# A change to a kernel

A Trainium2 kernel in Tile. Each change is traced through the code before it is run; then its result is given, and at the end why.

## The inputs

From the reference program:

~~~python
kernel_name = 'mk_conv_attn_hybrid_d4_conv_nchw96_8ba86c'
~~~

The reference program's inputs, by name, type and shape:

~~~text
x: float32 [4, 96, 64, 64]
L0_conv_ln_g: float32 [2, 96]
L0_conv_ln_b: float32 [2, 96]
L0_conv_in_w: float32 [2, 96, 384]
L0_conv_conv_w: float32 [2, 192, 4]
L0_conv_conv_b: float32 [2, 192]
L0_conv_xproj_w: float32 [2, 192, 38]
L0_conv_dt_w: float32 [2, 6, 192]
L0_conv_dt_b: float32 [2, 192]
L0_conv_A_log: float32 [2, 192, 16]
L0_conv_Dp: float32 [2, 192]
L0_conv_out_w: float32 [2, 192, 96]
L0_conv_gp_w: float32 [96, 96]
L0_conv_gp_b: float32 [96]
L0_conv_fus_w: float32 [96, 192]
L0_conv_fus_b: float32 [96]
L0_conv_bn_g: float32 [96]
L0_conv_bn_b: float32 [96]
L1_conv_conv_w: float32 [96, 1, 7, 7]
L1_conv_conv_b: float32 [96]
L1_conv_ln_g: float32 [96]
L1_conv_ln_b: float32 [96]
L1_conv_w1: float32 [96, 384]
L1_conv_b1: float32 [384]
L1_conv_w2: float32 [384, 96]
L1_conv_b2: float32 [96]
L1_conv_layer_scale: float32 [96, 1, 1]
L2_attn_Wqkv: float32 [96, 288]
L2_attn_bqkv: float32 [288]
L2_attn_Wff: float32 [96, 96]
L2_attn_bff: float32 [96]
L2_ffn_W1: float32 [384, 96]
L2_ffn_b1: float32 [384]
L2_ffn_W2: float32 [96, 384]
L2_ffn_b2: float32 [96]
L3_attn_w1: float32 [192, 96]
L3_attn_bn1_gamma: float32 [192]
L3_attn_bn1_beta: float32 [192]
L3_attn_bn1_mean: float32 [192]
L3_attn_bn1_var: float32 [192]
L3_attn_r: float32 [192, 192]
L3_attn_i: float32 [192, 192]
L3_attn_rb: float32 [192]
L3_attn_ib: float32 [192]
L3_attn_w2: float32 [96, 192]
L3_attn_bn2_gamma: float32 [96]
L3_attn_bn2_beta: float32 [96]
L3_attn_bn2_mean: float32 [96]
L3_attn_bn2_var: float32 [96]
L3_ffn_W1: float32 [384, 96]
L3_ffn_b1: float32 [384]
L3_ffn_W2: float32 [96, 384]
L3_ffn_b2: float32 [96]
~~~

## The kernel

This version passes the check below. Parts that the changes do not touch are left out, as marked.

~~~python
from contextlib import ExitStack
import numpy as np
import concourse.bass as bass
import concourse.tile as tile
from concourse import mybir
from concourse.masks import make_identity
F32 = mybir.dt.float32
F16 = mybir.dt.float16
F8 = mybir.dt.float8e5
BF16 = mybir.dt.bfloat16
AF = mybir.ActivationFunctionType
ALU = mybir.AluOpType
PSUM = bass.MemoryType.PSUM
DRAM = bass.MemoryType.DRAM
B, C, HW, L = 4, 96, 64, 4096
NT = B * L
T = 1024
NSC = L // T
MB = 512
EPS = 1e-5
DIN, NST, DTR = 192, 16, 6
HID = 384
# ... lines 23 to 26 left out
for _name, _w in (
    [(f"{k}{i}", w) for i in range(2) for k, w in (("ln_g", 1), ("ln_b", 1))]
    + [("gp_b", 1), ("fus_b", 1), ("bn_g", 1), ("bn_b", 1)]
    + [("c_b", 1), ("c_ln_g", 1), ("c_ln_b", 1), ("c_b2", 1), ("c_ls", 1)]
    + [("bff", 1), ("f2_b2", 1), ("f3_b2", 1), ("g2", 1), ("be2", 1), ("m2", 1), ("v2", 1)]
):
    V96[_name] = (_n, _w)
    _n += _w
# ... lines 35 to 41 stand in the diff
class Net:
    def __init__(self, tc, ins, out):
        self.tc, self.nc, self.ins, self.out = tc, tc.nc, ins, out
    def v(self, name, j=0, w=1):
        a = V96[name][0] + j
        return self.vec[:, a : a + w]
    def v128(self, name, j=0, w=1):
        a = V128[name][0] + j
        return self.vec128[:, a : a + w]
    def rsqrt(self, pool, src, name):
        nc = self.nc
        p, n = src.shape
# ... lines 54 to 57 left out
    def consts(self, ctx):
        tc, nc, ins = self.tc, self.nc, self.ins
        pool = ctx.enter_context(tc.tile_pool(name="const", bufs=1))
# ... lines 61 to 69 left out
        self.ident = pool.tile([128, 128], F32, name="ident")
        make_identity(nc, self.ident)
        self.center = pool.tile([C, C], F32, name="center")
        nc.vector.tensor_scalar_add(self.center, self.ident[:C, :C], -1.0 / C)
# ... lines 74 to 76 left out
    def layer0(self, dram, scratch):
        tc, nc, ins = self.tc, self.nc, self.ins
        x_in = ins["x"]
        with ExitStack() as ctx:
# ... lines 81 to 87 stand in the diff
                t = pool.tile(shape, dtype, name=name)
                nc.sync.dma_start(t, ins[name])
                return t
            def small(rows, cols):
                return psum.tile([128, MB], F32, name="w_ps", tag="ps")[:rows, :cols]
            w_x = cp.tile([C + 1, 2, 4, DIN], F32, name="w_x")
# ... lines 94 to 107 stand in the diff
            fbias = cp.tile([C, B], F32, name="fbias")
            pooled = cp.tile([C, B * NSC], F32, name="pooled")
            with tc.tile_pool(name="l0s", bufs=1) as wk:
                in_w = load(wk, "in_w", [C, 2, HID])
                nc.scalar.activation(nega, self.v128("A", 0, 48), AF.Exp)
                nc.vector.tensor_scalar_mul(nega, nega, -1.0)
                row = load(wk, "conv_rows", [1, 2 * 4 * DIN])
                one = wk.tile([1, C + 1], F32, name="one")
                nc.vector.memset(one, 1.0)
                rows = wk.tile([C + 1, 2 * 4 * DIN], F32, name="conv_taps")
                for a in range(0, 2 * 4 * DIN, MB):
                    ps = small(C + 1, MB)
                    nc.tensor.matmul(ps, one, row[:, a : a + MB], start=True, stop=True)
                    nc.scalar.copy(rows[:, a : a + MB], ps)
                rows = rows.rearrange("p (i k d) -> p i k d", i=2, k=4)
                bias = wk.tile([C + 1, 2, DIN], F32, name="conv_bias")
                nc.sync.dma_start(bias[C:], ins["conv_bias"])
                aug = wk.tile([C, C + 1], F32, name="aug")
                for i in range(2):
                    nc.vector.tensor_scalar_mul(aug[:, :C], self.ident[:C, :C], self.v(f"ln_g{i}"))
                    nc.vector.tensor_copy(aug[:, C:], self.v(f"ln_b{i}"))
                    ps = small(C + 1, HID)
                    nc.tensor.matmul(ps, aug, in_w[:, i], start=True, stop=True)
                    for k in range(4):
# ... lines 132 to 146 stand in the diff
            n = cp.tile([C + 1, T + 3], F32, name="n")
            nc.vector.memset(n[C:], 1.0)
            dbl = cp.tile([97 + DTR, T], F32, name="dbl")
            nc.vector.memset(dbl[C:], 1.0)
            r3s = [cp.tile([C, T], BF16, name=f"r3{k}") for k in range(2)]
            for r3 in r3s:
                nc.vector.memset(r3, 0.0)
            xd = dram.tile([C, B, T], F32, name="xd")
            halves = [slice(a, a + MB) for a in range(0, T, MB)]
            AHEAD = 3
            def tile_ps(rows=C):
                return psum.tile([128, MB], F32, name="ps", tag="ps")[:rows]
            def mm(ps, w, rhs, start=True, stop=True, shift=0, **kw):
# ... lines 160 to 190 stand in the diff
                for b in range(B):
                    for s in range(NSC):
                        xt = wk.tile([128, T + 1], F32, name="gp_x", tag="hs", bufs=9)[:C, :T]
                        nc.sync.dma_start(xt, x_in[b, :, s * T : (s + 1) * T])
# ... lines 195 to 197 left out
                pool4 = cp.tile([C, B], F32, name="pool4")
# ... lines 199 to 201 left out
                gp = cp.tile([C, B], F32, name="gp")
# ... lines 203 to 205 left out
                nc.tensor.matmul(ps, fus[:, 1, :], gp, start=True, stop=True)
# ... lines 207 to 212 left out
            def first_stage(k):
                b, s, i = items[k]
                m = made[k]
                steps = {}
                def at_slot(t):
                    def keep(f):
                        steps.setdefault(t - 24, []).append(f)
                    return keep
                @at_slot(-10)
# ... lines 222 to 227 left out
                @at_slot(-6)
                def _():
                    m["ps"] = [tile_ps(), tile_ps()]
                    for at, ps in zip(halves, m["ps"]):
                        nc.tensor.matmul(ps, self.center, m["xn"][:, at], start=True, stop=True)
                @at_slot(-5)
                def _():
                    m["sq"] = wk.tile([C, T], F32, name="sq", tag="sq")
                    for at, ps in zip(halves, m["ps"]):
                        nc.scalar.activation(m["sq"][:, at], ps, AF.Square)
                        nc.scalar.copy(n[:C, 3 + at.start : 3 + at.stop], ps)
                @at_slot(-4)
                def _():
                    m["ps"] = [tile_ps(), tile_ps()]
                    for at, ps in zip(halves, m["ps"]):
                        nc.tensor.matmul(ps, self.ones, m["sq"][:, at], start=True, stop=True)
                @at_slot(-3)
# ... lines 245 to 248 left out
                @at_slot(-2)
                def _():
                    for at, ps in zip(halves, m["ps"]):
                        x = n[:C, 3 + at.start : 3 + at.stop]
# ... lines 253 to 287 stand in the diff
                        nc.scalar.copy(dbl[:nb, at], ps[:nb])
                    cd = m["cd"] = dram.tile([2 * NST, T], F32, name="cd", tag="cd", bufs=2)
                    nc.sync.dma_start(cd, dbl[: 2 * NST])
                def less(r):
                    for at, ps in zip(halves, m["ps"]):
                        nc.tensor.matmul(ps[:C], part[:, r], r3[:, at], start=False, stop=True, skip_group_check=True)
                def next_part(r):
                    rows = slice(32 * r + 32, 32 * r + 64)
# ... lines 296 to 350 stand in the diff
                for s4 in range(4):
                    nc.sync.dma_start(
                        t[32 * s4 : 32 * s4 + 32], made["cd"][row + s4 : row + s4 + 1].to_broadcast([32, T])
# ... lines 354 to 380 stand in the diff
                mm(x, sel_b[:, order[t][1], :], made[k]["r3"])
                u = psum_x.tile([128, T], F32, name="u", tag="xu")
                return x, u
            def exp(m):
                k, t = divmod(m, NTL)
                h, g, j = order[t]
                col = items[k][2] * 24 + column(t)
# ... lines 388 to 391 left out
                made[k]["da", t] = da
                nc.scalar.activation(da, made[k]["dd", h, j], AF.Exp, scale=nega[:, col : col + 1])
            def times_b(m):
                k, t = divmod(m, NTL)
                h, g, j = order[t]
                u = made[k]["u", t] = wk.tile([128, T], F32, name="up", tag="up", bufs=2)
                nc.gpsimd.tensor_mul(u, made[k]["ud", h, j], made[k]["brep", g])
            def scan(m, x, u):
                k, t = divmod(m, NTL)
                b, s, i = items[k]
                h, g, j = order[t]
                if on_pool(m):
                    u = made[k].pop(("u", t))
                else:
                    nc.vector.tensor_mul(u, made[k]["ud", h, j], x)
                hs = made[k]["hs", t] = wk.tile([128, T + 1], F32, name="hs", tag="hs", bufs=9)
                col = column(t)
                st = state[:, b, i, col : col + 1]
                nc.vector.tensor_tensor_scan(hs[:, 1:], made[k].pop(("da", t)), u, 0.0 if s == 0 else st, ALU.mult, ALU.add)
            def times_c(m):
                k, t = divmod(m, NTL)
                hs = made[k]["hs", t]
                nc.gpsimd.tensor_mul(hs[:, :T], hs[:, 1:], made[k]["crep", order[t][1]])
            def keep_state(m):
                k, t = divmod(m, NTL)
                b, s, i = items[k]
# ... lines 418 to 456 stand in the diff
                        nc.scalar.activation(o[:, at], ps, AF.Identity, bias=fbias[:, b : b + 1])
# ... lines 458 to 481 stand in the diff
                    if 1 <= m <= last:
# ... lines 483 to 512 stand in the diff
            r = self.rsqrt(cp, mv[:, 1:2], "bn_r")
            nc.vector.tensor_mul(self.osc, r, self.v("bn_g"))
            nc.vector.tensor_mul(r, mv[:, 0:1], self.osc)
            nc.vector.tensor_sub(self.osh, self.v("bn_b"), r)
    def consts2(self, wk, small):
        tc, nc, ins = self.tc, self.nc, self.ins
        pool = self.pool2
        def load(name, shape, dtype=F32):
            t = pool.tile(shape, dtype, name=name)
            nc.sync.dma_start(t, ins[name])
            return t
        self.c_w1 = load("c_w1", [C, HID])
        self.c_w2 = load("c_w2", [128, 3, C])
        self.c_b1 = pool.tile([128, 3], F32, name="c_b1s")
        ps = small(128, 4)
# ... lines 528 to 531 left out
        nc.vector.tensor_add(self.c_b1, self.v128("c_b1", 0, 3), ps[:, :3])
# ... lines 533 to 539 left out
        self.wkv = load("wkv", [C + 1, 2 * C])
        self.wqt = load("wqt", [C, C + 1])
        self.wff = load("wff", [C, C])
        self.mask = load("mask", [C, C])
        self.ffn = {}
        for k in ("f2", "f3"):
            a = wk.tile([C, HID], F32, name="w1raw", tag="raww1")
            nc.sync.dma_start(a, ins[f"{k}_w1"])
            w1 = pool.tile([C, HID], F8, name=f"{k}w1q")
            nc.vector.tensor_copy(w1, a, saturate=False)
# ... lines 550 to 555 left out
            for b, src in ((b1, self.v128(f"{k}_b1", 0, 3)), (b2, self.v(f"{k}_b2"))):
                q = wk.tile(list(b.shape), F8, name="bq", tag=f"bq{b.shape[0]}{k}")
                nc.vector.tensor_copy(q, src, saturate=False)
                nc.vector.tensor_copy(b, q)
            self.ffn[k] = (w1, w2, b1, b2)
        self.a_w1 = load("a_w1", [C + 1, NF])
        rows = wk.tile([C + 1, 4, NF], F32, name="bn1_rows")
        nc.sync.dma_start(rows, ins["bn1_rows"].partition_broadcast(C + 1))
        s1 = wk.tile([C + 1, NF], F32, name="bn1_s")
        nc.scalar.activation(s1, rows[:, 3, :], AF.Sqrt, bias=self.eps[: C + 1])
        nc.vector.reciprocal(s1, s1)
        nc.vector.tensor_mul(s1, s1, rows[:, 0, :])
        nc.vector.tensor_mul(self.a_w1[:C], self.a_w1[:C], s1[:C])
        shift = wk.tile([C + 1, NF], F32, name="bn1_b")
        nc.vector.tensor_mul(shift, s1, rows[:, 2, :])
        nc.vector.tensor_sub(self.a_w1[C:], rows[C:, 1, :], shift[C:])
# ... lines 572 to 590 left out
    def layer1(self, scratch, t):
# ... lines 592 to 595 left out
        with ExitStack() as ctx:
# ... lines 597 to 599 left out
            with (
                tc.manual_schedule(engines=engines),
                tc.tile_pool(name="l1a", bufs=1) as wk,
                tc.tile_pool(name="l1ap", bufs=1, space=PSUM) as psum,
            ):
                for at in (slice(0, 2), slice(NR + 2, NR + 4)):
                    nc.gpsimd.memset(xt[:, :, :, at], 0.0)
                def tokens(b, s):
# ... lines 608 to 635 left out
                def load(g):
                    w = wk.tile([128, GC, 4, 128], F32, name="band", tag="band", bufs=3)
                    nc.sync.dma_start(w, ins["band"][g])
                    return w
# ... lines 640 to 669 left out
            psum = ctx.enter_context(tc.tile_pool(name="l1p", bufs=1, space=PSUM))
            acc, sq, xc, g = {}, {}, {}, {}
# ... lines 672 to 678 left out
            def centered(i):
# ... lines 680 to 683 left out
                xc[i] = wk.tile([C, MB], F32, name="xc", tag="xc", bufs=9)
# ... lines 685 to 699 left out
            def out(i):
                ps = psum.tile([C, MB], F32, name="m_ps", tag="m")
                for m in range(3):
                    nc.tensor.matmul(ps, self.c_w2[:, m, :], g[i][:, m, :], start=m == 0, stop=m == 2)
                g.pop(i)
                td = t[:, i * MB : (i + 1) * MB]
                nc.vector.scalar_tensor_tensor(td, ps, self.c_b2, td, ALU.add, ALU.add)
# ... lines 707 to 727 left out
    def norm_steps(self, t, wk, psum):
        nc = self.nc
        xc, sq, rs = {}, {}, {}
        def center(i):
            a = i * MB % NT
            xc[i] = psum.tile([C, MB], F32, name="xc_ps", tag="xc", bufs=3)
# ... lines 734 to 745 left out
    def layer2(self, t, h3):
# ... lines 747 to 750 left out
        with ExitStack() as ctx:
            wk = ctx.enter_context(tc.tile_pool(name="l2w", bufs=1))
            psum = ctx.enter_context(tc.tile_pool(name="l2p", bufs=1, space=PSUM))
# ... lines 754 to 758 left out
            hs = []
# ... lines 760 to 808 left out
            def out(i):
                ps = psum.tile([C, MB], F32, name="o_ps", tag="o")
                nc.tensor.matmul(ps, g[i // NB], block(i), start=True, stop=True)
                td = t[:, i * MB : (i + 1) * MB]
                nc.vector.scalar_tensor_tensor(td, ps, self.v("bff"), td, ALU.add, ALU.add)
# ... lines 814 to 846 left out
    def ffn_steps(self, k, t, wk, psum, tags, out=None):
        nc = self.nc
        w1, w2, b1, b2 = self.ffn[k]
# ... lines 850 to 879 left out
    def qffn(self, t, k, out):
# ... lines 881 to 883 left out
        with ExitStack() as ctx:
            wk = ctx.enter_context(tc.tile_pool(name=f"{k}w", bufs=2))
            psum = ctx.enter_context(tc.tile_pool(name=f"{k}p", bufs=1, space=PSUM))
# ... lines 887 to 901 left out
    def fourier(self, dram, t, h):
# ... lines 903 to 906 left out
        its = [(u, g) for u in range(len(units)) for g in range(0, CG, G)]
        with ExitStack() as ctx:
# ... lines 909 to 930 left out
            def norm(b):
# ... lines 932 to 934 left out
                order = steps[:1]
# ... lines 936 to 938 left out
            def w1(b, n):
# ... lines 940 to 1034 left out
            def over_k1(u, n, kept):
# ... lines 1036 to 1041 left out
                nc.scalar.copy(kept[u, n], ps.rearrange("p n a -> p (n a)"))
# ... lines 1043 to 1053 left out
            with tc.manual_schedule(engines=engines):
                for n in range(0, N2, 2):
                    w1(0, n)
                kept = {}
                for j in range(len(its) + 12):
                    main, fill = [], []
                    ub, k = divmod(j - 2 * PER, PER)
                    if j < len(its):
                        main.append(lambda j=j: over_n1(j))
                    blocks = [(ub, n) for n in (8 * k, 8 * k + 4)] if 0 <= ub < len(units) else []
                    if 2 <= j < len(its) + 2:
                        main.append(lambda j=j: fold(j - 2))
                    if blocks:
                        main.append(lambda: over_k1(*blocks[0], kept))
                    if 1 <= j < len(its) + 1:
                        main.append(lambda j=j: over_n2(j - 1))
                    if blocks:
                        main.append(lambda: (w2(*blocks[0], kept), over_k1(*blocks[1], kept)))
                    if 3 <= j < len(its) + 3:
                        main.append(lambda j=j: over_k2(j - 3))
                    if blocks:
                        main.append(lambda: w2(*blocks[1], kept))
                    u, k = divmod(j, PER)
                    if (j - 7) % PER == 0 and 0 <= (j - 7) // PER < len(units):
                        fill.append(lambda j=j: row64((j - 7) // PER))
                    if u + 2 < len(units):
# ... lines 1080 to 1083 left out
                        else:
                            fill += [lambda b=b, n=n: w1(b, n) for n in range(8 * k, 8 * k + 8, 2)]
# ... lines 1086 to 1092 left out
def build(tc, ins, out):
    net = Net(tc, ins, out)
    with ExitStack() as ctx:
        dram = ctx.enter_context(tc.tile_pool(name="dram", bufs=1, space=DRAM))
        scratch = dram.tile([C, NT], F32, name="scratch")
        net.consts(ctx)
        net.layer0(dram, scratch)
        net.pool2 = ctx.enter_context(tc.tile_pool(name="const2", bufs=1))
        tp = ctx.enter_context(tc.tile_pool(name="t", bufs=1))
        t = tp.tile([C, NT], F32, name="t")
        net.layer1(scratch, t)
        with tc.tile_pool(name="h3", bufs=1) as hp:
            h = hp.tile([C + 1, L], F32, name="h")
            net.layer2(t, h)
# ... lines 1107 to 1113 stand in the diff
    sel_b = np.stack([(k[:, None] % 32 == 4 * g + p[None] // 32) for g in range(4)], 1)
    sel_r = (p[:, None] % 32 == p[None, :32]).astype(f32)
    part = np.zeros((C, 2, C))
    for r in range(2):
        for q in range(r + 1, 3):
            part[32 * r : 32 * r + 32, r, 32 * q : 32 * q + 32] = -np.eye(32)
    mask = ((k[:, None] // 16 == k[None] // 16) * 0.25).astype(f32)
    a, k1 = np.arange(N1), np.arange(65)
    th = 2 * np.pi * np.outer(a, k1) / N1
    dft1 = np.concatenate([np.cos(th), -np.sin(th)], 1) / 64
    th = 2 * np.pi * np.outer(np.repeat(np.arange(N2), 4), k1) / L
    tre, tim = np.cos(th), -np.sin(th)
    twid = np.stack([np.concatenate([tre, tre], 1), np.concatenate([tim, -tim], 1)], 1)
    m = np.arange(N2)
    th = 2 * np.pi * np.outer(m, m) / N2
    eye = np.eye(4)
    bc, bs = np.kron(np.cos(th), eye), np.kron(np.sin(th), eye)
    dft2 = np.concatenate([-bs, bc, bs], 1)
    th = np.pi * np.outer(2 * m + 1, m) / N2
    dft64 = np.stack([np.kron(np.cos(th), eye), np.kron(-np.sin(th), eye)], 1)
    k1 = np.arange(64)
    tok = 32 * a[None] + m[:, None]
    th = 2 * np.pi * (k1[:, None, None] * tok[None] % L) / L
    idft = np.concatenate([np.cos(th), -np.sin(th)], 0) / 64
    idft[64] = (1 - 2 * (a % 2)) / 64
    idft[[0, 64]] /= 2
    return {
        "sel_b": sel_b.astype(f32),
        "part": part.astype(f32),
        "sel_r": sel_r,
# ... lines 1144 to 1150 left out
def _bands(w):
    y, x = np.meshgrid(np.arange(2), np.arange(HW), indexing="ij")
    y, x = y.reshape(-1), x.reshape(-1)
    dx = x[:, None] - x[None] + 3
    bands = np.zeros((C, 4, 128, 128), np.float32)
    for k, pairs in enumerate(((-1,), (0,), (1,), (-2, 2))):
        for j in pairs:
            dy = 2 * j + y[:, None] - y[None] + 3
            p, q = np.nonzero((dy >= 0) & (dy < 7) & (dx >= 0) & (dx < 7))
            bands[:, k, p, q] = w[:, dy[p, q], dx[p, q]]
    return bands.reshape(C // 4, 4, 4, 128, 128).transpose(0, 3, 1, 2, 4)
def _lay_out(i):
    f = {k: np.asarray(v) for k, v in i.items()}
    m = {k[8:]: v for k, v in f.items() if k.startswith("L0_conv_")}
    c = {k[8:]: v for k, v in f.items() if k.startswith("L1_conv_")}
    a = {k[8:]: v for k, v in f.items() if k.startswith("L3_attn_")}
# ... lines 1167 to 1170 left out
        v96[k] = m[k]
    v96 |= {"c_b": c["conv_b"], "c_ln_g": c["ln_g"], "c_ln_b": c["ln_b"], "c_b2": c["b2"], "c_ls": c["layer_scale"]}
    v96 |= {"bff": f["L2_attn_bff"], "f2_b2": f["L2_ffn_b2"], "f3_b2": f["L3_ffn_b2"]}
    v96 |= {"g2": a["bn2_gamma"], "be2": a["bn2_beta"], "m2": a["bn2_mean"], "v2": a["bn2_var"]}
# ... lines 1175 to 1181 stand in the diff
        v128[k] = np.tile(v.reshape(48, 4).T, (32, 1))
    vec128 = np.concatenate([v128[k].reshape(128, w) for k, (_, w) in V128.items()], 1)
    xp = m["xproj_w"]
    xp = np.concatenate([xp[..., DTR:]] * 3 + [xp[..., :DTR]], -1)
    fus = m["fus_w"].reshape(C, 2, C)
    wqkv, bqkv = f["L2_attn_Wqkv"], f["L2_attn_bqkv"]
    aug = np.concatenate([wqkv, bqkv[None]], 0)
    arrays = {
        "x": f["x"].reshape(B, C, L),
        "vec96": vec96,
        "vec128": vec128,
        "in_w": m["in_w"].transpose(1, 0, 2),
# ... lines 1194 to 1200 stand in the diff
        "gpw": m["gp_w"].T,
        "band": _bands(c["conv_w"].reshape(C, 7, 7)),
        "c_w1": c["w1"],
        "c_w2": c["w2"].reshape(3, 128, C).transpose(1, 0, 2),
        "ls_row": c["layer_scale"].reshape(1, C),
# ... lines 1206 to 1208 left out
        "bn1_rows": np.stack([a["bn1_gamma"], a["bn1_beta"], a["bn1_mean"], a["bn1_var"]])[None],
        "a_w1": np.concatenate([a["w1"].T, np.zeros((1, NF), np.float32)], 0),
        "a_w2": a["w2"],
    }
    for k in ("f2", "f3"):
        w = f"L{k[1]}_ffn_"
        arrays[f"{k}_w1"] = f[w + "W1"].T
        arrays[f"{k}_w2"] = f[w + "W2"].reshape(C, 3, 128).transpose(2, 1, 0)
    arrays |= _constants()
    return {k: np.ascontiguousarray(v) for k, v in arrays.items()}
def kernel(**inputs):
# ... lines 1220 to 1223 left out
    ins = {
        k: nc.dram_tensor(f"in_{k}", v.shape, mybir.dt.from_np(v.dtype), kind="ExternalInput").ap()
        for k, v in arrays.items()
# ... lines 1227 to 1230 left out
    r = run_bass_kernel_spmd(nc, [{f"in_{k}": v for k, v in arrays.items()}], core_ids=[0])
    return np.asarray(r.results[0]["out"]).reshape(B, C, HW, HW)
~~~

## The check

Each version is built for the chip and then run in the instruction-level simulator with its race detector on. The run must end, and the outputs must be finite and agree with the reference within bounds. A version can fail by a data race, a semaphore race, a deadlock, NaN or inf, wrong values, a read of memory that it has not written, or a refusal by the build. The simulator fills memory that was never written with NaN and refuses most reads of bytes that still belong to an earlier tile. Tile gives a tile its slot at its first write; tiles of one tag take their slots in the order in which the code first writes them, while other ready work may be reordered; a deadlock over slots is found when the kernel is built.

## Change 1, to the kernel above

~~~diff
--- before.py
+++ after.py
@@ -35,7 +35,7 @@
 NV96 = _n
 V128 = {}
 _n = 0
-for _name, _w in [("A", 48), ("Dp", 4), ("c_b1", 3), ("f2_b1", 3), ("f3_b1", 3), ("id", 48), ("rd", 48), ("rb", 48), ("ib", 48)]:
+for _name, _w in [("A", 48), ("Dp", 6), ("c_b1", 3), ("f2_b1", 3), ("f3_b1", 3), ("id", 48), ("rd", 48), ("rb", 48), ("ib", 48)]:
     V128[_name] = (_n, _w)
     _n += _w
 NV128 = _n
@@ -81,7 +81,7 @@
             cp = ctx.enter_context(tc.tile_pool(name="l0c", bufs=1))
             psum = ctx.enter_context(tc.tile_pool(name="l0p", bufs=2, space=PSUM))
             psum_x = ctx.enter_context(tc.tile_pool(name="l0x", bufs=2, space=PSUM))
-            psum_y = ctx.enter_context(tc.tile_pool(name="l0y", bufs=1, space=PSUM))
+            psum_y = ctx.enter_context(tc.tile_pool(name="l0y", bufs=2, space=PSUM))
             exp_ln = lambda: tc.keep_in_program_order(nc.scalar.preload_act_table_set(ACT_EXP_LN))
             exp_ln()
             def load(pool, name, shape, dtype=F32):
@@ -94,14 +94,14 @@
             w_z = cp.tile([C + 1, 2, DIN], F32, name="w_z")
             sel_b = cp.tile([C, 4, 128], BF16, name="sel_bq")
             part = cp.tile([C, 2, C], BF16, name="partq")
-            fo = cp.tile([128, 2, C], F32, name="fo")
-            dp = cp.tile([128, 2, 2, 128], F32, name="dp")
+            fo = cp.tile([128, 3, C], F32, name="fo")
+            dp = cp.tile([128, 2, 3, 128], F32, name="dp")
             sel_r = load(cp, "sel_r", [128, 32])
-            xproj = load(cp, "xproj", [128, 2, 2, 3 * 2 * NST + DTR])
+            xproj = load(cp, "xproj", [128, 3, 2, 3 * 2 * NST + DTR])
             dtw = cp.tile([97 + DTR, 2, DIN], F32, name="dtw")
             nc.vector.memset(dtw[:C], 0.0)
             nc.sync.dma_start(dtw[C:], ins["dtw"])
-            out_w = load(cp, "out_w", [128, 2, C])
+            out_w = load(cp, "out_w", [128, 3, C])
             fus = load(cp, "fus", [C, 2, C])
             gpw = load(cp, "gpw", [C, C])
             nega = cp.tile([128, 48], F32, name="nega")
@@ -132,15 +132,15 @@
                         nc.vector.tensor_mul(w_x[:, i, k], ps[:, :DIN], rows[:, i, k])
                     nc.vector.tensor_add(w_x[C:, i, 3], w_x[C:, i, 3], bias[C:, i])
                     nc.vector.tensor_copy(w_z[:, i], ps[:, DIN:])
-                    for h in range(2):
-                        nc.vector.tensor_scalar_mul(dp[:, i, h], self.ident, self.v128("Dp", 2 * i + h))
+                    for p in range(3):
+                        nc.vector.tensor_scalar_mul(dp[:, i, p], self.ident, self.v128("Dp", 3 * i + p))
                 nc.vector.tensor_copy(sel_b, load(wk, "sel_b", [C, 4, 128]))
                 nc.vector.tensor_copy(part, load(wk, "part", [C, 2, C]))
-                owt = load(wk, "out_wt", [C, 2 * 128])
-                for h in range(2):
+                owt = load(wk, "out_wt", [C, 3 * 128])
+                for p in range(3):
                     ps = small(128, C)
-                    nc.tensor.matmul(ps, owt[:, 128 * h : 128 * h + 128], fus[:, 0, :], start=True, stop=True)
-                    nc.vector.tensor_copy(fo[:, h, :], ps)
+                    nc.tensor.matmul(ps, owt[:, 128 * p : 128 * p + 128], fus[:, 0, :], start=True, stop=True)
+                    nc.vector.tensor_copy(fo[:, p, :], ps)
             wk = ctx.enter_context(tc.tile_pool(name="l0w", bufs=1))
             halo = cp.tile([C + 1, B, 2, 3], F32, name="halo")
             state = cp.tile([128, B, 2, 24], F32, name="state")
@@ -160,31 +160,24 @@
                 for at in halves:
                     at_in = slice(at.start + shift, at.stop + shift)
                     nc.tensor.matmul(ps[:, at], w, rhs[:, at_in], start=start, stop=stop, **kw)
-            place = [slice(a, a + MB) for a in range(0, T + MB, MB)]
-            parts = [[(slice(0, 128), at, slice(0, 128))] for at in halves]
-            parts.append([(slice(128, DIN), at, slice(64 * q, 64 * q + 64)) for q, at in enumerate(halves)])
-            def spread(w, rhs, shift, h):
-                out = []
-                for unit in parts[2 * h : 2 * h + 2]:
-                    ps = tile_ps(128)
-                    for cols, at, rows in unit:
-                        tokens = rhs[:, at.start + shift : at.stop + shift]
-                        nc.tensor.matmul(ps[rows], w[:, cols], tokens, start=True, stop=True, skip_group_check=True)
-                    out.append(ps)
-                return out
-            def mm_parts(ps, w0, w1, x, at, start=True):
-                q = slice(64 * (at.start // MB), 64 * (at.start // MB) + 64)
-                nc.tensor.matmul(ps, w0, x[:, at], start=start, stop=False)
-                nc.tensor.matmul(ps, w1[q], x[q, T:], start=False, stop=True)
-            def to_dram(x, name):
-                if x.shape[-1] == T:
-                    d = dram.tile([128, T], F32, name=name, tag=name, bufs=2)
-                    nc.sync.dma_start(d, x)
-                else:
-                    d = dram.tile([64, T], F32, name=name, tag=name, bufs=2)
-                    for q, at in enumerate(halves):
-                        nc.sync.dma_start(d[:, at], x[64 * q : 64 * q + 64])
-                return d
+            both = [(at, slice(64 * q, 64 * q + 64)) for q, at in enumerate(halves)]
+            def spread(ws, rhs, p):
+                ps = tile_ps(128)
+                for k, (w, shift) in enumerate(ws):
+                    for at, rows in both:
+                        nc.tensor.matmul(
+                            ps[rows],
+                            w[:, 64 * p : 64 * p + 64],
+                            rhs[:, at.start + shift : at.stop + shift],
+                            start=k == 0,
+                            stop=k == len(ws) - 1,
+                            skip_group_check=True,
+                        )
+                return ps
+            def join(pss, w, x, start=True):
+                for p in range(3):
+                    for ps, (at, rows) in zip(pss, both):
+                        nc.tensor.matmul(ps, w[rows, p], x[rows, p], start=start and p == 0, stop=p == 2)
             def exp_set():
                 nc.scalar.preload_act_table_set(ACT_EXP_LN)
             def global_pool():
@@ -253,35 +246,26 @@
                         nc.vector.tensor_mul(x, x, ps)
                     if s < NSC - 1:
                         nc.gpsimd.tensor_copy(halo[:, b, i], n[:, T:])
-                def conv(unit):
-                    ps = m["xc", unit] = tile_ps(128)
-                    for k in range(4):
-                        for cols, at, rows in parts[unit]:
-                            nc.tensor.matmul(
-                                ps[rows],
-                                w_x[:, i, k, cols],
-                                n[:, at.start + k : at.stop + k],
-                                start=k == 0,
-                                stop=k == 3,
-                                skip_group_check=True,
-                            )
-                for unit in range(3):
-                    at_slot(unit - 1)(lambda unit=unit: conv(unit))
-                    if unit == 0:
-                        at_slot(0)(lambda: m.update(xc=wk.tile([128, T + MB], F32, name="xc", tag="xc", bufs=2)))
-                    at_slot(unit)(lambda unit=unit: nc.scalar.copy(m["xc"][:, place[unit]], m["xc", unit]))
+                def parts_of(name, ws, rhs, slots, bufs):
+                    def into(p, ps):
+                        if p == 0:
+                            m[name] = wk.tile([128, 3, MB], F32, name=name, tag=name, bufs=bufs)
+                        nc.scalar.copy(m[name][:, p], ps)
+                    for p, (t, out) in enumerate(slots):
+                        at_slot(t)(lambda p=p: m.update({(name, p): spread(ws, rhs, p)}))
+                        at_slot(out)(lambda p=p: into(p, m[name, p]))
+                parts_of("xc", [(w_x[:, i, k], k) for k in range(4)], n, ((-1, 0), (0, 1), (2, 3)), 2)
                 @at_slot(3)
                 def _():
                     nc.scalar.activation(m["xc"], m["xc"], AF.Silu)
                     exp_set()
                 nb = 6 * NST + DTR
                 r3 = m["r3"] = r3s[k % 2]
-                @at_slot(6)
+                @at_slot(5)
                 def _():
                     m["ps"] = [tile_ps(128), tile_ps(128)]
-                    for at, ps in zip(halves, m["ps"]):
-                        mm_parts(ps[:nb], xproj[:, 0, i], xproj[:, 1, i], m["xc"], at)
-                @at_slot(7)
+                    join([ps[:nb] for ps in m["ps"]], xproj[:, :, i], m["xc"])
+                @at_slot(6)
                 def _():
                     for at, ps in zip(halves, m["ps"]):
                         nc.scalar.copy(r3[:32, at], ps[:32])
@@ -296,55 +280,42 @@
                     for at, ps in zip(halves, m["ps"]):
                         nc.scalar.copy(r3[rows, at], ps[rows])
                 for r in range(2):
-                    at_slot(8 + 2 * r)(lambda r=r: less(r))
-                    at_slot(9 + 2 * r)(lambda r=r: next_part(r))
-                def dt(h):
-                    m["ps"] = spread(dtw[:, i], dbl, 0, h)
-                def out(name, h):
-                    if h == 0:
-                        m[name] = wk.tile([128, T + MB], F32, name=name, tag=name, bufs=1 if name == "delta" else 2)
-                    for to, ps in zip(place[2 * h : 2 * h + 2], m["ps"]):
-                        nc.scalar.copy(m[name][:, to], ps)
-                at_slot(12)(lambda: dt(0))
-                at_slot(13)(lambda: out("delta", 0))
-                at_slot(13)(lambda: dt(1))
-                at_slot(14)(lambda: out("delta", 1))
-                @at_slot(15)
+                    at_slot(7 + 2 * r)(lambda r=r: less(r))
+                    at_slot(8 + 2 * r)(lambda r=r: next_part(r))
+                parts_of("delta", [(dtw[:, i], 0)], dbl, ((10, 11), (10, 11), (11, 12)), 1)
+                @at_slot(12)
                 def _():
                     nc.scalar.activation(m["delta"], m["delta"], AF.Softplus)
                     exp_set()
-                def z_in(h):
-                    m["ps"] = spread(w_z[:, i], n, 3, h)
-                at_slot(15)(lambda: z_in(0))
-                at_slot(16)(lambda: out("z", 0))
-                at_slot(16)(lambda: z_in(1))
-                at_slot(17)(lambda: out("z", 1))
-                @at_slot(16)
+                parts_of("z", [(w_z[:, i], 3)], n, ((13, 14), (13, 14), (14, 15)), 2)
+                @at_slot(13)
                 def _():
-                    m["dd"], m["ud"] = [], []
-                    for h in range(2):
-                        m["dd"].append(to_dram(m["delta"][:, T * h : T + MB * h], f"dd{h}"))
-                def du(h):
-                    to = slice(T * h, T + MB * h)
-                    u = wk.tile([128, T], F32, name="du", tag="du")[:, : T - MB * h]
-                    nc.gpsimd.tensor_mul(u, m["delta"][:, to], m["xc"][:, to])
-                    m["ud"].append(to_dram(u, f"ud{h}"))
-                at_slot(17)(lambda: du(0))
-                at_slot(21)(lambda: du(1))
+                    m["dd"] = dram.tile([DIN, T], F32, name="dd", tag="dd", bufs=2)
+                    for at, rows in both:
+                        nc.sync.dma_start(m["dd"].rearrange("(p c) t -> c p t", p=3)[:, :, at], m["delta"][rows])
+                def du(p, n):
+                    if p == 0:
+                        m["ud"] = dram.tile([DIN, T], F32, name="ud", tag="ud", bufs=2)
+                    of = slice(p, p + n)
+                    u = wk.tile([128, 2, MB], F32, name="du", tag="du")[:, :n]
+                    nc.gpsimd.tensor_mul(u, m["delta"][:, of], m["xc"][:, of])
+                    to = m["ud"].rearrange("(p c) t -> c p t", p=3)[:, of]
+                    for at, rows in both:
+                        nc.sync.dma_start(to[:, :, at], u[rows])
+                at_slot(14)(lambda: du(0, 1))
+                at_slot(20)(lambda: du(1, 2))
                 @at_slot(19)
                 def _():
                     nc.scalar.activation(m["z"], m["z"], AF.Silu)
                     exp_set()
-                for j in range(4):
-                    at_slot((19, 19, 20, 21)[j])(lambda j=j: load_d(m, "dd", 0, j))
-                    at_slot((19, 20, 22, 23)[j])(lambda j=j: load_d(m, "ud", 0, j))
-                for g, t in ((0, 20), (1, 22), (2, 25), (3, 27)):
+                for p in range(3):
+                    for j in range(2):
+                        at_slot((16, 24, 32)[p] + j)(lambda p=p, j=j: load_d(m, "dd", p, j))
+                        at_slot((18, 26, 34)[p] + j)(lambda p=p, j=j: load_d(m, "ud", p, j))
+                for g, t in ((0, 10), (1, 21), (3, 23), (2, 25)):
                     at_slot(t)(lambda g=g: load_c(m, g))
-                at_slot(18)(lambda: load_b(m, 2))
-                at_slot(22)(lambda: load_b(m, 3))
-                for j in range(2):
-                    at_slot((33, 34)[j])(lambda j=j: load_d(m, "dd", 1, j))
-                    at_slot((34, 36)[j])(lambda j=j: load_d(m, "ud", 1, j))
+                at_slot(12)(lambda: load_b(m, 3))
+                at_slot(15)(lambda: load_b(m, 2))
                 return steps
             def load_s(made, name, row, bufs):
                 t = wk.tile([128, T], F32, name=name, tag=name, bufs=bufs)
@@ -354,27 +325,28 @@
                     )
                 return t
             def load_c(made, g):
-                made["crep", g] = load_s(made, "crep", NST + 4 * g, 4)
+                made["crep", g] = load_s(made, "crep", NST + 4 * g, 5)
             def load_b(made, g):
-                made["brep", g] = load_s(made, f"brep{g}", 4 * g, 1)
-            def load_d(made, k, h, j):
-                t = wk.tile([128, T], F32, name=f"{k}b", tag=f"{k}b", bufs=5)
+                made["brep", g] = load_s(made, f"brep{g}", 4 * g, g - 1)
+            def load_d(made, k, p, j):
+                t = wk.tile([128, T], F32, name=f"{k}b", tag=f"{k}b", bufs=4)
+                row = 64 * p + 32 * j
                 for s4 in range(4):
-                    nc.sync.dma_start(t[32 * s4 : 32 * s4 + 32], made[k][h][32 * j : 32 * j + 32])
-                made[k, h, j] = t
+                    nc.sync.dma_start(t[32 * s4 : 32 * s4 + 32], made[k][row : row + 32])
+                made[k, p, j] = t
             items = [(b, s, i) for s in range(NSC) for i in range(2) for b in range(B)]
             made = [{} for _ in items]
-            order = [(0, g, j) for g in (0, 2, 1, 3) for j in range(4)]
-            order = order[:4] + order[4:6] + order[8:12] + order[12:14] + order[6:8] + order[14:16]
-            order += [(1, g, j) for g in (0, 1) for j in range(2)] + [(1, 3, 0), (1, 2, 0), (1, 2, 1), (1, 3, 1)]
-            pool_tiles = (4, 5, 10, 11, 14, 15, 20, 23)
+            eight = [(0, 0), (0, 1), (3, 0), (1, 1), (1, 0), (3, 1), (2, 0), (2, 1)]
+            order = [(p, g, j) for p in range(3) for g, j in eight]
+            pool_tiles = (2, 5, 7, 10, 13, 15, 18, 21)
+            group_starts = (0, 3, 6, 8, 11, 14, 16, 19, 22)
             NTL = len(order)
             last = len(items) * NTL
             def on_pool(m):
                 return m % NTL in pool_tiles
             def column(t):
                 h, g, j = order[t]
-                return (h * 4 + j) * 4 + g
+                return (h * 2 + j) * 4 + g
             def rep(m):
                 k, t = divmod(m, NTL)
                 x = psum_x.tile([128, T], F32, name="rep", tag="xu")
@@ -418,39 +390,37 @@
                 col = column(t)
                 if s < NSC - 1:
                     nc.scalar.copy(state[:, b, i, col : col + 1], made[k]["hs", t][:, T:])
-            def start_y(k, h):
-                y = made[k]["y"] = psum_y.tile([128, T], F32, name="y", tag="y")[:, : T - MB * h]
-                for at in place[: 2 - h]:
-                    rhs = made[k]["xc"][:, T * h + at.start : T * h + at.stop]
-                    nc.tensor.matmul(y[:, at], dp[:, items[k][2], h], rhs, start=True, stop=True)
-            def sum_y(k, ts, q):
-                for t in ts:
-                    h, g, j = order[t]
-                    nc.tensor.matmul(
-                        made[k]["y"][64 * q + 32 * j : 64 * q + 32 * j + 32] if h else made[k]["y"][32 * j : 32 * j + 32, halves[q]],
-                        sel_r,
-                        made[k]["hs", t][:, halves[q]],
-                        start=False,
-                        stop=True,
-                        skip_group_check=True,
-                    )
-            def gate(k, h):
-                z = made[k]["z"][:, T * h : T + MB * h]
-                nc.vector.tensor_mul(z, made[k]["y"], z)
+            def start_y(k, p):
+                y = made[k]["y", p] = psum_y.tile([128, MB], F32, name="y", tag="y")
+                nc.tensor.matmul(y, dp[:, items[k][2], p], made[k]["xc"][:, p], start=True, stop=True)
+            def sum_y(k, t0):
+                for q, at in enumerate(halves):
+                    for t in (t0, t0 + 1):
+                        p, g, j = order[t]
+                        row = 64 * q + 32 * j
+                        nc.tensor.matmul(
+                            made[k]["y", p][row : row + 32],
+                            sel_r,
+                            made[k]["hs", t][:, at],
+                            start=False,
+                            stop=True,
+                            skip_group_check=True,
+                        )
+            def gate(k, p):
+                z = made[k]["z"][:, p]
+                nc.vector.tensor_mul(z, made[k]["y", p], z)
             def project(k):
                 b, s, i = items[k]
-                x, z = made[k]["x"], made[k]["z"]
-                for at in halves:
-                    ps = made[k]["out", at.start] = tile_ps()
-                    nc.tensor.matmul(ps, fus[:, 0] if i else self.ident[:C, :C], x[:, at], start=True, stop=False)
-                    w = fo if i else out_w
-                    mm_parts(ps, w[:, 0], w[:, 1], z, at, start=False)
+                pss = made[k]["out"] = [tile_ps(), tile_ps()]
+                for at, ps in zip(halves, pss):
+                    w = fus[:, 0] if i else self.ident[:C, :C]
+                    nc.tensor.matmul(ps, w, made[k]["x"][:, at], start=True, stop=False)
+                join(pss, fo if i else out_w, made[k]["z"], start=False)
             def finish(k):
                 b, s, i = items[k]
                 o = wk.tile([C, T], F32, name="o", tag="sq")
                 a = b * L + s * T
-                for at in halves:
-                    ps = made[k]["out", at.start]
+                for at, ps in zip(halves, made[k]["out"]):
                     if i == 0:
                         nc.scalar.copy(o[:, at], ps)
                     else:
@@ -458,24 +428,20 @@
                         nc.vector.bn_stats(self.stats[:, (a + at.start) // MB, :], o[:, at])
                 nc.sync.dma_start(scratch[:, a : a + T] if i else xd[:, b], o)
                 made[k].clear()
-            b_slots = {1: 4, 2: 5, 6: 10, 8: 11, 11: 14, 12: 15, 15: 20, 19: 23}
-            sums = {5: [((0, 1, 2, 3), 0)], 7: [((0, 1, 2, 3), 1)], 9: [((4, 5, 6, 7), 0)], 10: [((4, 5, 6, 7), 1)]}
-            sums |= {13: [((8, 10, 9, 11), 0)], 14: [((8, 10, 9, 11), 1)], 17: [((12, 14, 13, 15), 0)]}
-            sums |= {18: [((12, 14, 13, 15), 1)], 22: [((16, 17), 0), ((16, 17), 1), ((18, 19), 0), ((18, 19), 1)]}
-            sums |= {25: [((20, 23), 0), ((20, 23), 1), ((21, 22), 0), ((21, 22), 1)]}
+            b_slots = {2: 5, 4: 7, 7: 10, 9: 13, 12: 15, 15: 18, 18: 21, 23: NTL + 2}
             engines = {mybir.EngineType.PE, mybir.EngineType.DVE, mybir.EngineType.Activation, mybir.EngineType.Pool}
             with tc.manual_schedule(engines=engines):
                 gp = global_pool()
                 stages = [first_stage(k) for k in range(len(items))]
                 first = min(stages[0])
-                for m in range(first, last + 8):
+                for m in range(first, last + 17):
                     k, t = divmod(m, NTL)
                     if 0 <= m < last:
                         scan(m, *xu)
                     if 0 <= m + 1 < last:
                         if on_pool(m + 1):
                             exp(m + 1)
-                        elif (t + 1) % NTL in (0, 6, 12, 16, 18, 21):
+                        elif (t + 1) % NTL in group_starts:
                             xu = rep(m + 1)
                     if 0 <= m + AHEAD < last and not on_pool(m + AHEAD):
                         exp(m + AHEAD)
@@ -483,30 +449,27 @@
                         times_c(m - 1)
                     if 3 <= m < last + 3:
                         keep_state(m - 3)
-                    if 0 <= m < last and t in b_slots:
+                    if -1 <= m and t in b_slots and m - t + b_slots[t] < last:
                         times_b(m - t + b_slots[t])
                     for k0 in range(max(k - 1, 0), min(k + 1, len(items))):
                         at = m - NTL * k0
-                        if at == 3:
-                            start_y(k0, 0)
-                        if at == 20:
-                            start_y(k0, 1)
-                        for ts, q in sums.get(at, ()):
-                            sum_y(k0, ts, q)
-                        if at == 19:
-                            gate(k0, 0)
-                        if at == 25:
+                        for p in range(3):
+                            if at == 8 * p + 3:
+                                start_y(k0, p)
+                            if at - 8 * p in (4, 6, 8, 10):
+                                sum_y(k0, at - 4)
+                            if at == 8 * p + 11:
+                                gate(k0, p)
+                        if at == 34:
                             made[k0]["x"] = load_x(*items[k0])
-                        if at == 26:
-                            gate(k0, 1)
-                        if at == 28:
+                        if at == 39:
                             project(k0)
-                        if at == 29:
+                        if at == 40:
                             finish(k0)
                     for k0 in range(max(k - 1, 0), min(k + 3, len(items))):
                         for f in stages[k0].get(m - NTL * k0, ()):
                             f()
-                    if m in (-20, -17, -14, -11, 3, 5):
+                    if m in (-20, -17, -14, -11, 16, 17):
                         next(gp)
             mv = cp.tile([C, 2], F32, name="mv")
             nc.vector.bn_aggr(mv, self.stats)
@@ -1107,7 +1070,7 @@
             net.fourier(dram, t, h)
         net.qffn(t, "f3", out)
 def _parts(a):
-    return np.stack([a[:128], np.concatenate([a[128:]] * 2)], 1)
+    return np.concatenate([np.moveaxis(a.reshape(3, 64, *a.shape[1:]), 0, 1)] * 2)
 def _constants():
     f32 = np.float32
     p, k = np.arange(128), np.arange(C)
@@ -1175,7 +1138,7 @@
     vec96 = np.concatenate([v96[k].reshape(C, w) for k, (_, w) in V96.items()], 1)
     v128 = {}
     v128["A"] = m["A_log"].reshape(2, 6, 32, 4, 4).transpose(4, 2, 0, 1, 3).reshape(128, 48)
-    v128["Dp"] = _parts(m["Dp"].T).transpose(0, 2, 1).reshape(128, 4)
+    v128["Dp"] = _parts(m["Dp"].T).transpose(0, 2, 1).reshape(128, 6)
     for k, v in (("c_b1", c["b1"]), ("f2_b1", f["L2_ffn_b1"]), ("f3_b1", f["L3_ffn_b1"])):
         v128[k] = v.reshape(3, 128).T
     for k, v in (("rd", np.diagonal(a["r"])), ("id", np.diagonal(a["i"])), ("rb", a["rb"]), ("ib", a["ib"])):
@@ -1194,7 +1157,7 @@
         "xproj": _parts(xp.transpose(1, 0, 2)),
         "dtw": np.concatenate([m["dt_w"].transpose(1, 0, 2), m["dt_b"][None]], 0),
         "out_w": _parts(m["out_w"][0]),
-        "out_wt": np.concatenate([m["out_w"][1].T, m["out_w"][1, 128:].T], 1),
+        "out_wt": _parts(m["out_w"][1]).transpose(2, 1, 0).reshape(C, 3 * 128),
         "conv_rows": m["conv_w"].transpose(0, 2, 1).reshape(1, -1),
         "conv_bias": m["conv_b"].reshape(1, 2, DIN),
         "fus": fus.transpose(2, 1, 0),
~~~

### Trace

1. The diff, hunk by hunk.
 - `Dp` grows from 4 to 6 columns of `vec128`.
 - `psum_y` goes from `bufs=1` to `bufs=2`.
 - `fo`, `dp`, `xproj`, `out_w` take a middle index of 3.
 - The setup loops go over `p in range(3)`.
 - `place`, `parts`, `mm_parts`, `to_dram` are replaced by `both`, `spread` and `join`.
 - `first_stage`: `parts_of` makes `xc` (2 bufs), `delta` (1) and `z` (2), each `[128, 3, MB]`. Slots are renumbered, and `dd`/`ud` become one DRAM tile each.
 - Loads: `crep` 5 bufs, `brep{g}` g-1 bufs, `ddb`/`udb` 4 bufs.
 - `order`, `pool_tiles`, `column` are new.
 - `start_y`, `sum_y`, `gate` and `project` use three 64-channel parts, and `finish` takes its two tiles from `made[k]["out"]`. The main loop calls them at new positions, with `project` at 39 and `finish` at 40.
 - The host layouts `_parts`, `Dp` and `out_wt` follow.

2. PSUM banks. Tag `ps` is `[128, 512]` F32, one bank, 2 buffers. Tag `xu` is `[128, 1024]`, two banks, 2 buffers. Tag `y` is now one bank, 2 buffers. The sum is 2 + 4 + 2 = 8 banks, the full 16 KiB, so it fits. A total for SBUF cannot be formed from the printed lines.

3. Host layout. `_parts` reshapes 192 rows to (3, 64), moves 64 to the front and doubles it, giving `[128, 3, ...]`. Partition 64q+c, part p holds channel 64p+c. `Dp` gives (128, 2, 3), flattened to 6 and read at `3 * i + p`. `out_wt` becomes (C, 3, 128), read at `128 * p`. The A column `(h * 2 + j) * 4 + g` runs over 6 × 32-channel blocks, as the `reshape(2, 6, 32, 4, 4)` does. All agree.

4. Operands. `spread` writes `ps[0:64]` and `ps[64:128]`, with weights `[97, 64]`. `join` contracts 64 partitions that start at 0 or 64 on both operands. `sum_y` writes 32 rows at 0, 32, 64 or 96 after a full-width `start=True` by `dp`. `start_y` precedes the first `sum_y` (8p+3 against 8p+4). These positions are legal tile positions.

5. Groups and Pool tiles. `group_starts` gives a `rep` at t = 0, 3, 6. Tiles 2, 5, 7 go to Pool, with g = 3, 3, 2, for which `brep` exists. With t = 23 at m = -1, `times_b(-1 - 23 + 26)` is tile 2, written before `scan(2)`. Tiles 3 and 4 share g = 1. No undefined `u` is read.

6. The clock of stages. `steps.setdefault(t - 24, [])` and the call at `m - NTL * k0` put slot t of item k at m = 24k + t - 24. Measured from item k, slot t of item k+2 therefore runs at 24 + t.
 - `xc` (2 bufs): the copy into part 0 is slot 0, so item k+2 writes at 24. The last readers of item k are `start_y(k, 2)` at 19 and `du` at -4. The buffer is free by then.
 - `delta` (1 buf): part 0 is written in slot 11 and last read by `du(1, 2)` in slot 20. The next item writes in slot 35, so it is free.
 - `y` (2 bufs): part p starts at 8p+3, part p+2 at 8p+19, and the gate of part p is at 8p+11. Free.

7. `z` (2 bufs): the slots are `((13, 14), (13, 14), (14, 15))`. The first write is `into(0)` in slot 14. Item k+2 reaches it at 24 + 14 = 38 relative to item k. Who last reads `z` of item k? The gates are at 11, 19 and 27. Then `join(pss, fo if i else out_w, made[k]["z"], start=False)` sits inside `project`, at `if at == 39`. The third `z` therefore asks for a buffer one slot before the code emits the last reader of the first. For k = 0, `z` of item 2 is first written at m = 38 and `project(0)` comes at m = 39. Items 0 and 1 hold both buffers at that moment.

8. Is this merely a delay? A late copy on ScalarE would do no harm if PE could still reach `project(0)`. Tag `ps` decides that. At m = 37 (slot 13 of item 2) `spread` for parts 0 and 1 takes both `ps` buffers. Each is released only when its `nc.scalar.copy(m[name][:, p], ps)` has run. At m = 38 the order of registration is `into(0)`, `into(1)`, then `spread` for part 2, which calls `tile_ps(128)` and needs a `ps` buffer. At m = 39 `project(0)` calls `tile_ps()` twice.

9. The cycle for item 2.
 - `into(0)` and `into(1)` both write `z` of item 2, so both wait for `z` of item 0.
 - `z` of item 0 is released by the matmuls of `project(0)`.
 - Those matmuls write new `ps` tiles, which come after the `ps` tile of part 2 in code order.
 - The tile of part 2 has no buffer until `into(0)` or `into(1)` frees one.
 No instruction in this ring can start. Could reordering rescue it by running `project(0)` first? Tiles of one tag are first written in code order, so `project(0)` cannot take a `ps` buffer before part 2. Even if it could, both are held by parts 0 and 1. Program order on PE only strengthens the ring.

10. Could another line loosen it? `finish` calls `made[k].clear()` at 40, later still, and it frees only Python names. `z` has its own tag and an explicit `bufs` of 2, and `ps` comes from `psum` with `bufs=2`. Items number 4 × 2 × 4 = 32, so item 2 exists. In the removed code `out("z", 0)` stood in slot 16, at 40 relative to item k, and `project` at 28, so no such ring arose.

11. Remaining places, briefly. In `project` at 39, the second `ps` tile waits for `into(2)` of `z` in slot 15, emitted later in the same trip on ScalarE. That alone would only delay PE. `ddb` and `udb` with 4 buffers: part 2 `dd` loads at 8, after the last exp of part 0 at 4. Part 2 `ud` loads at 10, after `scan` of t = 7. `hs` of tile t is read by `sum_y` at t+4 at the latest, within 9 buffers. `brep2` is last read for tile 15 at t = 12 and reloaded at 15.

12. Weighing. Layouts, banks and accumulation close. The ring over `z` and `ps` at m = 37 to 39 does not depend on timing and is a cycle of slot waits, which is found when the kernel is built. The forecast is a deadlock.

Verdict before the run: it deadlocks (chance of passing: 5 in 100).

### Result

The version deadlocked.

~~~text
DeadlockException: Deadlock detected!
Tile ps_1228 (needed by I-1229, InstMatmult from kernel.py::168) is waiting for a slot of tag 'ps' (without tag= or offset=, a tile's tag is its name) of pool 'l0p' (bufs=2); all of that tag's slots are held by ps_1203, ps_1206.
Tile z_1225 (needed by I-1226, InstTensorCopy from kernel.py::253) is waiting for a slot of tag 'z' (without tag= or offset=, a tile's tag is its name) of pool 'l0w' (bufs=2); all of that tag's slots are held by z_358, z_735.
Tile crep_1375 (needed by I-1376, InstDMACopy from kernel.py::323) is waiting for a slot of tag 'crep' (without tag= or offset=, a tile's tag is its name) of pool 'l0w' (bufs=5); all of that tag's slots are held by crep_1146, crep_656, crep_880, crep_914, crep_969.
Tile ddb_1434 (needed by I-1435, InstDMACopy from kernel.py::335) is waiting for a slot of tag 'ddb' (without tag= or offset=, a tile's tag is its name) of pool 'l0w' (bufs=4); all of that tag's slots are held by ddb_1094, ddb_1112, ddb_1280, ddb_1294.
Tile x_1622 (needed by I-1623, InstDMACopy from kernel.py::204) is waiting for a slot of tag 'x' (without tag= or offset=, a tile's tag is its name) of pool 'l0w' (bufs=2); all of that tag's slots are held by x_1127, x_1236.
If the tiles on a line above must be live at the same time, raise bufs= for their tag or give some of them another tag.
  line 1192, in kernel: with tile.TileContext(nc) as tc:
~~~

## Trying a fix

Steps 7 to 9 found this ring. `z_1225` waits for `z_358` or `z_735`; `ps_1228` waits for `ps_1203` or `ps_1206`. `project` must precede the slot 13 `spread` in code, and `finish` the slot 14 copies. Moving both two trips earlier supplies that without another buffer.

~~~diff
--- before.py
+++ after.py
@@ -463,7 +463,7 @@
                         if at == 34:
                             made[k0]["x"] = load_x(*items[k0])
-                        if at == 39:
+                        if at == 37:
                             project(k0)
-                        if at == 40:
+                        if at == 38:
                             finish(k0)
                     for k0 in range(max(k - 1, 0), min(k + 3, len(items))):
~~~

At 37 `project` takes both `ps` slots before the new `z` matmuls; at 38 `finish` frees them before `into(0)` asks for the old `z`. The last gate is at 27, `load_x` at 34, and the preceding `delta` copy at 36, so operands are ready. No tile is added. Hidden risks are the SBUF total, where the printed changes net under 3 KiB more per partition, and left-out lines or a value error that the deadlock masked. Chance of passing: 84 in 100.

The patched version passed the check.

The run confirms the cure: with both reordered the build completes and the check passes; the patched version was not run on a chip. Moving only `project` or only `finish` was not tested. The patch gives up two trips of slack between `load_x` at 34 and `project`, keeps every buffer count, and adds no wait beyond the new order. After it, `last + 15` would suffice for the loop bound; `last + 17` is harmless.

## Why change 1 failed

Part of the deciding rule is in the setup: tiles of one tag are first written in code order; the rest is that a tile without a free slot waits for the last use of an earlier one. If that last use itself needs a slot that can come free only after the waiting tile has been written, the ring cannot open. Slot t of item k runs at m = 24k + t − 24, which puts the reader behind the writer here.

In the old code `out("z", 0)` ran at 40 relative to item k and `project` at 28, so `z` was free twelve trips before its slot was asked for.

On a chip. The build stops while the instructions are being ordered, so no program exists and nothing reaches a chip.

The trace in hindsight. Steps 7 to 9 decided it, and the message confirms `ps` and `z`.

Two details are false. Step 4: "with weights `[97, 64]`" does not hold for `delta`; `dtw` has 97 + 6 = 103 rows. Step 11: "the last exp of part 0 at 4" is wrong; tile 7 is a Pool tile, so `exp(m + 1)` issues it at m = 6. That still precedes the `dd` load at 8.

Step 11 left `crep` unchecked. The patched version leaves its five buffers and its load slots alone and passes, so its wait was downstream, as were those of `ddb` and `x`. No SBUF total was formed; the pass shows that it fits.

To carry over. When a change moves pipeline slots, find for each tag with n buffers the trip where tile k+n of that tag is first written and the trip where tile k of that tag is last used; if the write comes first, check whether that last use waits, for data, for a slot or through its engine's program order, on anything that can run only after the blocked write.
